# A change to a kernel

A Trainium2 kernel in Tile. Each change is traced through the code before it is run; then its result is given, and at the end why.

## The inputs

From the reference program:

~~~python
kernel_name = 'mk_hybrid_d1_jaxref_r4_9c7f5c'
~~~

The reference program's inputs, by name, type and shape:

~~~text
L0_attn_a_x: float32 [2, 1024, 512]
L0_attn_a_Wq: float32 [512, 512]
L0_attn_a_bq: float32 [512]
L0_attn_a_Wk: float32 [512, 512]
L0_attn_a_bk: float32 [512]
L0_attn_a_Wv: float32 [512, 512]
L0_attn_a_bv: float32 [512]
L0_attn_a_Wbeta: float32 [512, 4]
L0_attn_a_bbeta: float32 [4]
L0_attn_a_Walpha: float32 [512, 4]
L0_attn_a_balpha: float32 [4]
L0_attn_b_W_q: float32 [512, 512]
L0_attn_b_W_k: float32 [512, 512]
L0_attn_b_W_v: float32 [512, 512]
L0_attn_b_W_o: float32 [512, 512]
L0_ffn_wq_gate: int32 [1408, 512]
L0_ffn_s_gate: float32 [1408]
L0_ffn_wq_up: int32 [1408, 512]
L0_ffn_s_up: float32 [1408]
L0_ffn_wq_down: int32 [512, 1408]
L0_ffn_s_down: float32 [512]
~~~

## The kernel

This version passes the check below. Lines that stand in the diff are not repeated here, as marked.

~~~python
# ... lines 1 to 5 stand in the diff
from concourse.masks import make_identity
from concourse._compat import with_exitstack
F32 = mybir.dt.float32
F32R = mybir.dt.float32r
I32 = mybir.dt.int32
AF = mybir.ActivationFunctionType
ALU = mybir.AluOpType
AX = mybir.AxisListType
P = 128
D = 512
KD = D // P
T = 1024
NB = 2
NT = NB * T // P
H = 4
HID = 1408
KH = HID // P
ST = 4
NST = NT // ST
# ... lines 25 to 37 stand in the diff
    pp = ctx.enter_context(tc.tile_pool(name="psum", bufs=8, space=bass.MemoryType.PSUM))
    def psum(name):
        return pp.tile([P, 512], F32, tag="ps", name=name)
    ident = cp.tile([P, P], F32, name="ident")
    make_identity(nc, ident)
    ones = cp.tile([P, P], F32, name="ones")
    nc.gpsimd.memset(ones, 1.0)
    le = cp.tile([P, P], F32, name="le")
    nc.gpsimd.affine_select(
        out=le, in_=ones, compare_op=ALU.is_ge, fill=0.0, base=0, pattern=[[1, P]], channel_multiplier=-1
# ... lines 48 to 66 stand in the diff
        nc.tensor.matmul(ps, lhs_lo, rhs_hi, start=False, stop=last)
    def new_xT(name):
# ... lines 69 to 76 stand in the diff
        mv = mp.tile([P, 2], F32, tag="mv", name=f"mv_{name}")
        nc.vector.bn_aggr(mv, bn)
        ve = mp.tile([P, 1], F32, tag="ve", name=f"ve_{name}")
        nc.vector.tensor_scalar(ve, mv[:, 1:2], EPS, None, ALU.add)
        rs = mp.tile([P, 1], F32, tag="rs", name=f"rs_{name}")
# ... lines 82 to 169 stand in the diff
            zb, za = z[:, :, 0:4], z[:, :, 4:8]
            e = sm([2, ST, 4], "e")
            nc.vector.scalar_tensor_tensor(e[:, 0], zb, -1.0, zb, ALU.mult, ALU.max)
            nc.vector.tensor_scalar(e[:, 1], za, -87.0, None, ALU.max)
            nc.scalar.activation(e, e, AF.Exp, scale=-1.0)
            u = sm([2, ST, 4], "u")
            nc.vector.tensor_scalar(u, e, 1.0, None, ALU.add)
            r = sm([2, ST, 4], "r")
            nc.vector.reciprocal(r, u)
            la = sm([ST, 4], "la")
            nc.vector.tensor_scalar(la, r[:, 1], 1e-6, None, ALU.add)
            nc.scalar.activation(la, la, AF.Ln)
            lu = sm([ST, 4], "lu")
            nc.scalar.activation(lu, u[:, 0], AF.Ln)
            c = sm([ST, 4], "c")
            nc.vector.scalar_tensor_tensor(c, u[:, 0], 1.0, e[:, 0], ALU.subtract, ALU.subtract)
            nc.vector.tensor_tensor(c, c, r[:, 0], ALU.mult)
# ... lines 187 to 207 stand in the diff
                mm3(
                    ps,
                    w[:, h * P : (h + 1) * P],
                    w[:, 512 + h * P : 512 + (h + 1) * P],
                    xh[:, k, :],
                    xl[:, k, :],
                    k == 0,
# ... lines 215 to 244 stand in the diff
                ps = psum(f"p{nm}{t}")
# ... lines 246 to 257 stand in the diff
            s1 = mp.tile([P, H], F32, tag="s1", name=f"s1{t}")
# ... lines 259 to 265 stand in the diff
                nc.vector.tensor_tensor(s2, s1, ec[:, 1, i, :], ALU.mult)
                kw = tl("kw", t)
                nc.gpsimd.tensor_tensor(kw, kf, s2.unsqueeze(2).to_broadcast([P, H, P]), ALU.mult)
            kva[t] = kb, kw, v
        def scores(t):
            st, i = divmod(t, ST)
            kb, kw, v = kva[t]
            pkT = psum(f"pkT{t}").rearrange("p (h c) -> p h c", h=H)
# ... lines 274 to 280 stand in the diff
                for h in range(H):
                    nc.tensor.matmul(pd[:, h, :], kw[:, h, :], v[:, h, :], start=True, stop=True)
                new = tl("state", t, pool=a3)
                if t % NC == 0:
                    nc.vector.tensor_copy(new, pd)
                else:
                    old = tl("sdec", t)
                    nc.gpsimd.tensor_tensor(
                        old, sta[t], ec[:, 2, i, :].unsqueeze(2).to_broadcast([P, H, P]), ALU.mult
                    )
                    nc.vector.tensor_tensor(new, pd, old, ALU.add)
                sta[t + 1] = new
            if t > 0:
                chunk_out(t - 1)
            pS = psum(f"pS{t}").rearrange("p (h c) -> p h c", h=H)
            for h in range(H):
                nc.tensor.matmul(pS[:, h, :], kT[:, h, :], qTa[st][:, h, bass.ts(i, P)], start=True, stop=True)
            at = tl("at", t)
            nc.vector.tensor_tensor(at, pS, deca[t], ALU.mult)
            ata[t] = at
        def chunk_out(t):
            st, i = divmod(t, ST)
            v = kva[t][2]
            ec = sca[st][1]
            xr = xp.tile([P, D], F32, tag="xres", name=f"xra{t}")
            nc.sync.dma_start(out=xr, in_=x_in[t * P : (t + 1) * P, :])
            xr3 = xr.rearrange("p (h c) -> p h c", h=H)
            pl = psum(f"pl{t}").rearrange("p (h c) -> p h c", h=H)
            for h in range(H):
                nc.tensor.matmul(pl[:, h, :], ata[t][:, h, :], v[:, h, :], start=True, stop=True)
            nc.vector.tensor_tensor(xr3, pl, xr3, ALU.add)
            if t % NC > 0:
                pg = psum(f"pg{t}").rearrange("p (h c) -> p h c", h=H)
                for h in range(H):
                    nc.tensor.matmul(
                        pg[:, h, :], qTa[st][:, h, bass.ts(i, P)], sta[t][:, h, :], start=True, stop=True
                    )
                for h in range(H):
                    nc.vector.scalar_tensor_tensor(
# ... lines 320 to 382 stand in the diff
                    for s in range(2):
                        ps = psum(f"pgu{nm}{st}_{j}_{s}")
                        for k in range(KD):
                            w = wgu[j][:, s * 512 + k * P : s * 512 + (k + 1) * P]
                            nc.tensor.matmul(ps, w, xh[:, k, :], start=k == 0, stop=False)
                            nc.tensor.matmul(ps, w, xl[:, k, :], start=False, stop=k == KD - 1)
                        pgu.append(ps)
                    sg = fp.tile([P, 512], F32, tag="sg", name=f"sg{nm}{st}_{j}")
                    nc.scalar.activation(sg, pgu[0], AF.Silu, scale=sg_s[:, j : j + 1])
                    hh = f1.tile([P, 512], F32R, tag="hh", name=f"hh{nm}{st}_{j}")
                    hl = f1.tile([P, 512], F32R, tag="hl", name=f"hl{nm}{st}_{j}")
# ... lines 394 to 425 stand in the diff
            xh, xl = xT
            qh = b1.tile([P, KD, 512], F32R, tag="qh", name=f"qh{name}")
            ql = b1.tile([P, KD, 512], F32R, tag="ql", name=f"ql{name}")
            for m in range(KD):
                ps = psum(f"pqb{name}_{m}")
                for k in range(KD):
                    mm3(
                        ps,
                        wm[k][:, m * P : (m + 1) * P],
                        wm[k][:, 512 + m * P : 512 + (m + 1) * P],
                        xh[:, k, :],
                        xl[:, k, :],
                        k == 0,
                        k == KD - 1,
                    )
                split(qh[:, m, :], ql[:, m, :], ps)
            return qh, ql
        def scores_b(b, i):
            t = b * NK + i
            qh, ql = qTs[b, i // ST]
            cs = bass.ts(i % ST, P)
            pS = []
            mx = mp.tile([P, 2], F32, tag="mx", name=f"mx{t}")
            for s in range(2):
                xh, xl = xTs[b, s]
                ps = psum(f"psc{t}_{s}")
                for k in range(KD):
                    mm3(ps, qh[:, k, cs], ql[:, k, cs], xh[:, k, :], xl[:, k, :], k == 0, k == KD - 1)
                nc.vector.tensor_reduce(mx[:, s : s + 1], ps, AX.X, ALU.max)
                pS.append(ps)
            nm = mp.tile([P, 1], F32, tag="nm", name=f"nm{t}")
            nc.vector.tensor_tensor(nm, mx[:, 0:1], mx[:, 1:2], ALU.max)
            nc.vector.tensor_scalar(nm, nm, -SC, None, ALU.mult)
            pe = bp.tile([P, T], F32, tag="pe", name=f"pe{t}")
            rs = mp.tile([P, 2], F32, tag="rsum", name=f"rsum{t}")
            for s in range(2):
                nc.scalar.activation(
                    pe[:, s * 512 : (s + 1) * 512],
                    pS[s],
                    AF.Exp,
                    bias=nm,
                    scale=SC,
                    accum_out=rs[:, s : s + 1],
                )
            ri = mp.tile([P, 1], F32, tag="ri", name=f"ri{t}")
            nc.vector.tensor_tensor(ri, rs[:, 0:1], rs[:, 1:2], ALU.add)
            nc.vector.reciprocal(ri, ri)
            pes[t] = pe, ri
        def probs_T(b, i):
            t = b * NK + i
            pe, ri = pes[t]
            pts = []
            for s in range(2):
                ps = psum(f"ppt{t}_{s}").rearrange("p (k c) -> p k c", k=4)
                for k in range(4):
                    nc.tensor.transpose(ps[:, k, :], pe[:, (s * 4 + k) * P : (s * 4 + k + 1) * P], ident)
                th = bp.tile([P, 4, P], F32R, tag=f"pth{s}", name=f"pth{t}_{s}")
                tlo = bp.tile([P, 4, P], F32R, tag=f"ptl{s}", name=f"ptl{t}_{s}")
                split(th, tlo, ps)
                pts.append((th, tlo))
            ptT[t] = pts, ri
        def out_b(b, i):
            t = b * NK + i
            pts, ri = ptT[t]
            xr = xp.tile([P, D], F32, tag="xres", name=f"xrb{t}")
            nc.sync.dma_start(out=xr, in_=x2[t])
            po = psum(f"pob{t}")
            for k in range(NK):
                th, tlo = pts[k // 4]
                mm3(po, th[:, k % 4, :], tlo[:, k % 4, :], vs[b, k][0], vs[b, k][1], k == 0, k == NK - 1)
            nc.vector.scalar_tensor_tensor(xr, po, ri, xr, ALU.mult, ALU.add)
            nc.sync.dma_start(out=x3[t], in_=xr)
        def v_tile(b, kt):
            xh, xl = xTs[b, kt // ST]
            cs = bass.ts(kt % ST, P)
            ps = psum(f"pvb{b}_{kt}")
            for k in range(KD):
                w = wvo[k]
                mm3(ps, xh[:, k, cs], xl[:, k, cs], w[:, 0:512], w[:, 512:1024], k == 0, k == KD - 1)
            h_ = b1.tile([P, 512], F32R, tag=f"vh{kt}", name=f"vh{b}_{kt}")
            l_ = b1.tile([P, 512], F32R, tag=f"vl{kt}", name=f"vl{b}_{kt}")
# ... lines 507 to 527 stand in the diff
            for i in range(NK):
                if i + 1 < NK:
# ... lines 530 to 543 stand in the diff
    c = np.ascontiguousarray
    n = {k: np.asarray(v) for k, v in i.items()}
    def hid_cols(w):
        return w.T.reshape(KD, P, KH, P).transpose(2, 1, 0, 3)
    return {
        "x": c(n[A + "x"].reshape(NB * T, D)),
        "Wq": c(n[A + "Wq"]),
# ... lines 551 to 560 stand in the diff
        "Wo": c(n[B + "W_o"]),
        "wgu": c(
# ... lines 563 to 571 stand in the diff
    import concourse.tile as _tile
    from concourse import mybir as _mybir
    from concourse.bass_utils import run_bass_kernel_spmd as _run
    nc = _bacc.Bacc("TRN2", target_bir_lowering=False, num_devices=1)
    arrays, args = {}, {}
    for name, v in _layouts(inputs).items():
        arrays[f"in_{name}"] = v
        args[name] = nc.dram_tensor(
            f"in_{name}", v.shape, _mybir.dt.from_np(v.dtype), kind="ExternalInput"
        ).ap()
    o = nc.dram_tensor("out_0", (NB * T, D), F32, kind="ExternalOutput").ap()
    with _tile.TileContext(nc, schedule_with_timeline_sim=True) as tc:
        hybrid_block_kernel(tc, args, o)
    r = _run(nc, [arrays], core_ids=[0])
    return r.results[0]["out_0"].reshape(NB, T, D)
~~~

## The check

Each version is built for the chip and then run in the instruction-level simulator with its race detector on. The run must end, and the outputs must be finite and agree with the reference within bounds. A version can fail by a data race, a semaphore race, a deadlock, NaN or inf, wrong values, a read of memory that it has not written, or a refusal by the build. The simulator fills memory that was never written with NaN and refuses most reads of bytes that still belong to an earlier tile. Tile gives a tile its slot at its first write; tiles of one tag take their slots in the order in which the code first writes them, while other ready work may be reordered; a deadlock over slots is found when the kernel is built.

## Change 1, to the kernel above

~~~diff
--- before.py
+++ after.py
@@ -1,5 +1,5 @@
 import math
-from contextlib import ExitStack
+from contextlib import ExitStack, nullcontext
 import concourse.bass as bass
 import concourse.tile as tile
 from concourse import mybir
@@ -25,13 +25,15 @@
 NC = T // P
 EPS = 1e-5
 ZERO_POINT = 128.0
+WARM = 8
 @with_exitstack
 def hybrid_block_kernel(ctx: ExitStack, tc: tile.TileContext, a, out):
     nc = tc.nc
     cp = ctx.enter_context(tc.tile_pool(name="const", bufs=1))
     wp = ctx.enter_context(tc.tile_pool(name="weights", bufs=12))
-    sp = ctx.enter_context(tc.tile_pool(name="stage", bufs=2))
+    sp = ctx.enter_context(tc.tile_pool(name="stage", bufs=4))
     xp = ctx.enter_context(tc.tile_pool(name="x", bufs=2))
+    yp = ctx.enter_context(tc.tile_pool(name="y", bufs=1))
     tp = ctx.enter_context(tc.tile_pool(name="xT", bufs=3))
     mp = ctx.enter_context(tc.tile_pool(name="small", bufs=4))
     dp = ctx.enter_context(tc.tile_pool(name="dram", bufs=1, space=bass.MemoryType.DRAM))
@@ -48,19 +50,27 @@
     )
     gt = cp.tile([P, P], F32, name="gt")
     nc.vector.tensor_tensor(gt, ones, le, ALU.subtract)
-    gt_r = cp.tile([P, P], F32R, name="gt_r")
-    nc.vector.tensor_copy(gt_r, gt)
+    fold_f = cp.tile([48, 8], F32, name="fold_f")
+    nc.vector.tensor_reduce(
+        fold_f, ident[0:48, 0:64].rearrange("p (a b c) -> p c a b", a=2, b=4)[:, :, :, 0:2], AX.XY, ALU.add
+    )
+    fold = cp.tile([48, 8], F32R, name="fold")
+    nc.vector.tensor_copy(fold, fold_f)
     mhalf = cp.tile([P, 1], F32, name="mhalf")
     nc.gpsimd.memset(mhalf, -0.5)
-    def split(hi, lo, src):
+    def split(hi, lo, src, eng=None):
         nc.scalar.copy(hi, src)
-        nc.vector.tensor_tensor(lo, src, hi.bitcast(F32), ALU.subtract)
-    def load_split(tag, src_ap, name):
-        stg = sp.tile([P, 1024], F32, tag="stg", name=f"stg_{name}")
-        nc.sync.dma_start(out=stg[:, 0:512], in_=src_ap)
+        (eng or nc.vector).tensor_tensor(lo, src, hi.bitcast(F32), ALU.subtract)
+    def load_split(tag, src_ap, name, eng=None):
+        stg = sp.tile([P, 512], F32, tag="stg", name=f"stg_{name}")
+        nc.sync.dma_start(out=stg, in_=src_ap)
         w = wp.tile([P, 1024], F32R, tag=tag, name=name)
-        split(w[:, 0:512], w[:, 512:1024], stg[:, 0:512])
+        split(w[:, 0:512], w[:, 512:1024], stg, eng)
         return w
+    def load_codes(dst, src_ap, name):
+        stg = sp.tile([P, 512], I32, tag="stg", name=f"stg_{name}")
+        nc.sync.dma_start(out=stg, in_=src_ap)
+        nc.gpsimd.tensor_scalar(dst, stg, -ZERO_POINT, 1.0, ALU.add, ALU.mult)
     def mm3(ps, lhs_hi, lhs_lo, rhs_hi, rhs_lo, first, last):
         nc.tensor.matmul(ps, lhs_hi, rhs_hi, start=first, stop=False)
         nc.tensor.matmul(ps, lhs_hi, rhs_lo, start=False, stop=False)
@@ -69,8 +79,8 @@
         xh = tp.tile([P, KD, 512], F32R, tag="xh", name=f"xh_{name}")
         xl = tp.tile([P, KD, 512], F32R, tag="xl", name=f"xl_{name}")
         return xh, xl
-    def layernorm_T(src, xT, i, name):
-        xin = xp.tile([P, D], F32, tag="xin", name=f"xin_{name}")
+    def layernorm(src, name, tag="xin"):
+        xin = xp.tile([P, D], F32, tag=tag, name=f"xin_{name}")
         nc.sync.dma_start(out=xin, in_=src)
         bn = mp.tile([P, 6], F32, tag="bn", name=f"bn_{name}")
         nc.vector.bn_stats(bn, xin)
@@ -82,88 +92,128 @@
         nc.gpsimd.tensor_tensor(rs, ve, mhalf, ALU.pow)
         xn = xp.tile([P, D], F32, tag="xn", name=f"xn_{name}")
         nc.vector.tensor_scalar(xn, xin, mv[:, 0:1], rs, ALU.subtract, ALU.mult)
+        return xn
+    def layernorm_T(src, xT, i, name, tag="xin"):
+        xn = layernorm(src, name, tag)
         ps = psum(f"pxT_{name}").rearrange("p (k c) -> p k c", k=KD)
         for k in range(KD):
             nc.tensor.transpose(ps[:, k, :], xn[:, k * P : (k + 1) * P], ident)
         xh, xl = xT
         cs = bass.ts(i, P)
         split(xh[:, :, cs], xl[:, :, cs], ps)
-    bq_s = cp.tile([P, H], F32, name="bq_s")
-    bk_b = cp.tile([P, D], F32, name="bk_b")
-    bv_b = cp.tile([P, D], F32, name="bv_b")
-    bab_b = cp.tile([P, 2 * H], F32, name="bab_b")
-    sg_s = cp.tile([P, KH], F32, name="sg_s")
-    su_s = cp.tile([P, KH], F32, name="su_s")
-    sd_b = cp.tile([P, D], F32, name="sd_b")
+    cols = cp.tile([P, H + 2 * KH], F32, name="cols")
+    bq_s, sg_s, su_s = cols[:, 0:H], cols[:, H : H + KH], cols[:, H + KH : H + 2 * KH]
+    rows = cp.tile([P, 3 * D + 2 * H], F32, name="rows")
+    bk_b, bv_b, sd_b = (rows[:, n * D : (n + 1) * D] for n in range(3))
+    bab_b = rows[:, 3 * D : 3 * D + 2 * H]
     def load_consts():
-        nc.sync.dma_start(out=bq_s, in_=a["bq"])
-        nc.sync.dma_start(out=bk_b, in_=a["bk"].partition_broadcast(P))
-        nc.sync.dma_start(out=bv_b, in_=a["bv"].partition_broadcast(P))
-        nc.sync.dma_start(out=bab_b, in_=a["bab"].partition_broadcast(P))
-        nc.sync.dma_start(out=sg_s, in_=a["sg"])
-        nc.sync.dma_start(out=su_s, in_=a["su"])
-        nc.sync.dma_start(out=sd_b, in_=a["sd"].partition_broadcast(P))
+        nc.sync.dma_start(out=cols, in_=a["cols"])
+        nc.sync.dma_start(out=rows, in_=a["rows"].partition_broadcast(P))
     x_in = a["x"]
     x1 = [dp.tile([P, D], F32, tag=f"x1_{t}", name=f"x1_{t}") for t in range(NT)]
     x2 = [dp.tile([P, D], F32, tag=f"x2_{t}", name=f"x2_{t}") for t in range(NT)]
     x3 = [dp.tile([P, D], F32, tag=f"x3_{t}", name=f"x3_{t}") for t in range(NT)]
+    cl_d = [dp.tile([16, P], F32, tag=f"cl_{g}", name=f"cl_{g}") for g in range(NST)]
+    vo_d = [dp.tile([P, 1024], F32, tag=f"vo_{k}", name=f"vo_{k}") for k in range(KD)]
     m_d = [dp.tile([P, 1024], F32, tag=f"m_{k}", name=f"m_{k}") for k in range(KD)]
-    vo_d = [dp.tile([P, 1024], F32, tag=f"vo_{k}", name=f"vo_{k}") for k in range(KD)]
-    def weight_product(pool, lhsT_d, rhs_d, dst, name):
-        lw, rw = [], []
+    def weight_product(lhsT_d, rhs_d, name):
+        ps = [psum(f"p{name}{m}") for m in range(KD)]
         for k in range(KD):
-            lw.append(load_split("w4", lhsT_d[k * P : (k + 1) * P, :], f"{name}l{k}"))
-            rw.append(load_split("w4", rhs_d[k * P : (k + 1) * P, :], f"{name}r{k}"))
-        for m in range(KD):
-            ps = psum(f"p{name}{m}")
-            for k in range(KD):
+            lw = load_split("w4", lhsT_d[k * P : (k + 1) * P, :], f"{name}l{k}")
+            rw = load_split("w4", rhs_d[k * P : (k + 1) * P, :], f"{name}r{k}", nc.gpsimd)
+            for m in range(KD):
                 mm3(
-                    ps,
-                    lw[k][:, m * P : (m + 1) * P],
-                    lw[k][:, 512 + m * P : 512 + (m + 1) * P],
-                    rw[k][:, 0:512],
-                    rw[k][:, 512:1024],
+                    ps[m],
+                    lw[:, m * P : (m + 1) * P],
+                    lw[:, 512 + m * P : 512 + (m + 1) * P],
+                    rw[:, 0:512],
+                    rw[:, 512:1024],
                     k == 0,
                     k == KD - 1,
                 )
-            w = pool.tile([P, 1024], F32R, tag="wsp", name=f"{name}s{m}")
-            split(w[:, 0:512], w[:, 512:1024], ps)
-            nc.sync.dma_start(out=dst[m], in_=w.bitcast(F32))
+            yield ps
+    def spill(pool, tag, ps, dst, name):
+        for m in range(KD):
+            hi, lo = (pool.tile([P, 512], F32R, tag=tag, name=f"{name}{m}_{j}") for j in range(2))
+            split(hi, lo, ps[m])
+            nc.sync.dma_start(out=dst[m][:, 0:512], in_=hi.bitcast(F32))
+            nc.sync.dma_start(out=dst[m][:, 512:1024], in_=lo.bitcast(F32))
+    lnT, lnY = {}, {}
+    def ln_step(src, nm, st, i):
+        if i < ST:
+            if i == 0:
+                lnY[nm, st] = yp.tile([P, 4, KD, ST, 32], F32, tag="y", name=f"y_{nm}{st}")
+            t = st * ST + i
+            xn = layernorm(src[t], f"{nm}{t}")
+            nc.vector.transpose(
+                lnY[nm, st][:, :, :, i, :], xn.rearrange("p (k b q) -> p b k q", k=KD, b=4)
+            )
+        if i == ST - 1:
+            y = lnY.pop((nm, st))
+            xh, xl = lnT[nm, st] = new_xT(f"{nm}{st}")
+            xf = xl.bitcast(F32).rearrange("p k (i b q) -> p (k i) b q", i=ST, b=4)
+            for b in range(4):
+                for c in range(4):
+                    nc.sync.dma_start(
+                        out=xf[32 * b : 32 * (b + 1), :, c, :],
+                        in_=y[32 * c : 32 * (c + 1), b].rearrange("p k i q -> p (k i) q"),
+                    )
+        if i == ST:
+            xh, xl = lnT[nm, st]
+            for k in range(KD):
+                split(xh[:, k, :], xl[:, k, :], xl[:, k, :].bitcast(F32))
     with ExitStack() as actx:
         ap = actx.enter_context(tc.tile_pool(name="attn_a", bufs=2))
         a1 = actx.enter_context(tc.tile_pool(name="attn_a1", bufs=1))
         a3 = actx.enter_context(tc.tile_pool(name="attn_a3", bufs=3))
-        xTa, sca, qTa, kva, ata, deca, sta = {}, {}, {}, {}, {}, {}, {}
+        normed = {}
+        xTa, aba, gta, sca, qTa, kva, ata, deca, sta = {}, {}, {}, {}, {}, {}, {}, {}, {}
         wqkv = {}
-        wab = a1.tile([P, KD, 16], F32R, name="wab")
+        wab = a1.tile([P, KD, 48], F32R, name="wab")
         def load_wab():
-            stg = sp.tile([P, 1024], F32, tag="stg", name="stg_ab")
-            abs_ = stg[:, 0 : KD * 8].rearrange("p (k c) -> p k c", k=KD)
-            nc.sync.dma_start(out=abs_, in_=a["Wab"].rearrange("(k p) c -> p k c", p=P))
-            split(wab[:, :, 0:8], wab[:, :, 8:16], abs_)
+            stg = sp.tile([P, 512], F32, tag="stg", name="stg_ab")
+            ab = stg[:, 0 : KD * 8].rearrange("p (k c) -> p k c", k=KD)
+            nc.sync.dma_start(out=ab, in_=a["Wab"].rearrange("(k p) c -> p k c", p=P))
+            for c in (0, 32):
+                split(wab[:, :, c : c + 8], wab[:, :, c + 8 : c + 16], ab)
+            nc.vector.tensor_scalar(
+                wab[:, :, 16:32], ident[:, 0 : KD * 16].rearrange("p (k c) -> p k c", k=KD), 0.0, None, ALU.mult
+            )
         def load_wqkv(nm):
-            wqkv[nm] = [load_split("w4", a[nm][k * P : (k + 1) * P, :], f"{nm}{k}") for k in range(KD)]
+            wqkv[nm] = [
+                load_split("w4", a[nm][k * P : (k + 1) * P, :], f"{nm}{k}", nc.gpsimd if k % 2 else None)
+                for k in range(KD)
+            ]
+        xa = [x_in[t * P : (t + 1) * P, :] for t in range(NT)]
         def ln_tile(t):
             st, i = divmod(t, ST)
             if i == 0:
                 xTa[st] = new_xT(f"a{st}")
-            layernorm_T(x_in[t * P : (t + 1) * P, :], xTa[st], i, f"a{t}")
-        def gates(st):
+            tag = "xres" if t < 8 and t % 4 > 1 else "xin"
+            layernorm_T(xa[t], xTa[st], i, f"a{t}", tag)
+        def gate_proj(st):
             xh, xl = xTa[st]
             pab = psum(f"pab{st}")
+            for k in range(KD):
+                nc.tensor.matmul(pab[0:48, :], wab[:, k, :], xh[:, k, :], start=k == 0, stop=False)
+                nc.tensor.matmul(pab[0:48, :], wab[:, k, :], xl[:, k, :], start=False, stop=k == KD - 1)
+            ab = ap.tile([48, 512], F32R, tag="ab", name=f"ab{st}")
+            nc.scalar.copy(ab, pab[0:48, :])
+            nc.vector.tensor_tensor(ab[32:48, :], pab[32:48, :], ab[32:48, :].bitcast(F32), ALU.subtract)
+            aba[st] = ab
+        def gates(st):
+            ab = aba[st]
+            pz = psum(f"pz{st}")
             for i in range(ST):
-                cs = bass.ts(i, P)
-                o = pab[:, i * 8 : (i + 1) * 8]
-                for k in range(KD):
-                    mm3(
-                        o, xh[:, k, cs], xl[:, k, cs], wab[:, k, 0:8], wab[:, k, 8:16], k == 0, k == KD - 1
-                    )
+                nc.tensor.matmul(
+                    pz[:, i * 8 : (i + 1) * 8], ab[:, bass.ts(i, P)], fold, start=True, stop=True
+                )
             def sm(shape, nm, dt=F32):
                 return a3.tile([P] + shape, dt, tag=nm, name=f"{nm}_{st}")
             z = sm([ST, 8], "z")
             nc.vector.tensor_tensor(
                 z,
-                pab[:, 0 : ST * 8].rearrange("p (i c) -> p i c", i=ST),
+                pz[:, 0 : ST * 8].rearrange("p (i c) -> p i c", i=ST),
                 bab_b.unsqueeze(1).to_broadcast([P, ST, 8]),
                 ALU.add,
             )
@@ -187,21 +237,35 @@
             nc.vector.tensor_tensor(lu, lu, c, ALU.subtract)
             beta = sm([ST, 4], "beta")
             nc.vector.scalar_tensor_tensor(beta, zb, 0.0, lu, ALU.max, ALU.add)
-            la_h = sm([ST, 4], "la_h", F32R)
-            la_l = sm([ST, 4], "la_l", F32R)
-            nc.vector.tensor_copy(la_h, la)
-            nc.vector.tensor_tensor(la_l, la, la_h.bitcast(F32), ALU.subtract)
+            gta[st] = beta, la
+        def decays(st):
+            beta, la = gta[st]
             pcum = psum(f"pcum{st}")
             la2 = la.rearrange("p i h -> p (i h)")
-            for n, m in enumerate((le, gt, ones)):
+            for n, m in enumerate((le, gt)):
                 nc.tensor.matmul(pcum[:, n * 16 : (n + 1) * 16], m, la2, start=True, stop=True)
-            ec = sm([3, ST, 4], "ec")
-            nc.scalar.activation(ec.rearrange("p n i h -> p (n i h)"), pcum[:, 0:48], AF.Exp)
-            sca[st] = beta, ec, la_h, la_l
+            ec = a3.tile([P, 3, ST, 4], F32, tag="ec", name=f"ec_{st}")
+            ecf = ec.rearrange("p n i h -> p (n i h)")
+            nc.scalar.activation(ecf[:, 0:32], pcum[:, 0:32], AF.Exp)
+            ncl = a3.tile([P, 16], F32, tag="ncl", name=f"ncl_{st}")
+            nc.vector.tensor_scalar(ncl, pcum[:, 0:16], -1.0, None, ALU.mult)
+            nc.vector.tensor_tensor(ecf[:, 32:48], pcum[:, 16:32], ncl, ALU.subtract)
+            nc.scalar.activation(ecf[:, 32:48], ecf[:, 32:48], AF.Exp)
+            sca[st] = beta, ec, ncl
+        def decay_rows(st):
+            ncl = sca[st][2]
+            pr = psum(f"pr{st}")
+            nc.tensor.transpose(pr[0:16, 0:P], ncl, ident)
+            clr = ap.tile([16, P], F32, tag="clr", name=f"clr_{st}")
+            nc.vector.tensor_copy(clr, pr[0:16, 0:P])
+            nc.sync.dma_start(out=cl_d[st], in_=clr)
         def q_head(st, h):
             xh, xl = xTa[st]
             if h == 0:
+                gate_proj(st)
                 qTa[st] = ap.tile([P, H, 512], F32, tag="qT", name=f"qT{st}")
+            if h == 3 and st > 0:
+                decay_rows(st)
             ps = psum(f"pq{st}_{h}")
             for k in range(KD):
                 w = wqkv["Wq"][k]
@@ -215,30 +279,37 @@
                     k == KD - 1,
                 )
             nc.scalar.activation(qTa[st][:, h, :], ps, AF.Identity, bias=bq_s[:, h : h + 1])
+            if h == 1:
+                gates(st)
+            if h == 2 and st > 0:
+                decays(st)
         def tl(nm, t, dt=F32, pool=None):
             return (pool or ap).tile([P, H, P], dt, tag=nm, name=f"{nm}{t}")
         def decay(t):
             st, i = divmod(t, ST)
-            _, _, la_h, la_l = sca[st]
-            parg = psum(f"parg{t}")
-            ms = []
-            for j, l in enumerate((la_h, la_l)):
-                m = tl(f"m{j}", t, F32R)
-                nc.gpsimd.tensor_tensor(
-                    m,
-                    le.unsqueeze(1).to_broadcast([P, H, P]),
-                    l[:, i, :].bitcast(F32).unsqueeze(2).to_broadcast([P, H, P]),
-                    ALU.mult,
-                )
-                nc.tensor.matmul(parg, gt_r, m.rearrange("p h c -> p (h c)"), start=j == 0, stop=j == 1)
+            ncl = sca[st][2]
+            row = tl("row", t)
+            nc.sync.dma_start(
+                out=row.rearrange("p h c -> p (h c)"),
+                in_=cl_d[st][i * H : (i + 1) * H, :].rearrange("h c -> (h c)").partition_broadcast(P),
+            )
+            nc.gpsimd.affine_select(
+                out=row,
+                in_=row,
+                compare_op=ALU.is_ge,
+                fill=1e30,
+                base=0,
+                pattern=[[0, H], [1, P]],
+                channel_multiplier=-1,
+            )
             dec = tl("dec", t)
-            nc.scalar.activation(dec.rearrange("p h c -> p (h c)"), parg, AF.Exp)
-            nc.gpsimd.tensor_tensor(dec, dec, le.unsqueeze(1).to_broadcast([P, H, P]), ALU.mult)
+            for h in range(H):
+                n = i * H + h
+                nc.scalar.activation(dec[:, h, :], row[:, h, :], AF.Exp, bias=ncl[:, n : n + 1], scale=-1.0)
             deca[t] = dec
         def kv_tile(t):
             st, i = divmod(t, ST)
             xh, xl = xTa[st]
-            beta, ec, _, _ = sca[st]
             cs = bass.ts(i, P)
             kv = []
             for nm, b in (("Wk", bk_b), ("Wv", bv_b)):
@@ -246,12 +317,17 @@
                 for k in range(KD):
                     w = wqkv[nm][k]
                     mm3(ps, xh[:, k, cs], xl[:, k, cs], w[:, 0:512], w[:, 512:1024], k == 0, k == KD - 1)
-                o = tl(f"s{nm}", t, pool=a3)
+                o = tl(f"s{nm}", t, pool=a3 if nm == "Wv" else ap)
                 nc.vector.tensor_tensor(o.rearrange("p h d -> p (h d)"), ps, b, ALU.add)
                 kv.append(o)
-            kf, v = kv
+            kva[t] = kv
+        def k_norm(t, after=None):
+            st, i = divmod(t, ST)
+            beta, ec, _ = sca[st]
+            kf, v = kva[t]
             sq = tl("sq", t)
-            nc.scalar.activation(sq, kf, AF.Square)
+            with tc.issue_after(after) if after is not None else nullcontext():
+                squared = nc.scalar.activation(sq, kf, AF.Square).ins
             ss = mp.tile([P, H], F32, tag="ss", name=f"ss{t}")
             nc.vector.tensor_reduce(ss, sq, AX.X, ALU.add)
             nc.vector.tensor_scalar(ss, ss, 1e-24, None, ALU.max)
@@ -259,7 +335,8 @@
             nc.gpsimd.tensor_tensor(s1, ss, mhalf.to_broadcast([P, H]), ALU.pow)
             nc.vector.tensor_tensor(s1, s1, beta[:, i, :], ALU.mult)
             kb = tl("kb", t)
-            nc.vector.tensor_tensor(kb, kf, s1.unsqueeze(2).to_broadcast([P, H, P]), ALU.mult)
+            scaled = nc.vector.tensor_tensor(kb, kf, s1.unsqueeze(2).to_broadcast([P, H, P]), ALU.mult).ins
+            normed[t] = squared, scaled
             kw = None
             if t % NC < NC - 1:
                 s2 = mp.tile([P, H], F32, tag="s2", name=f"s2{t}")
@@ -274,7 +351,9 @@
             for h in range(H):
                 nc.tensor.transpose(pkT[:, h, :], kb[:, h, :], ident)
             kT = tl("kT", t)
-            nc.scalar.copy(kT, pkT)
+            copied = nc.scalar.copy(kT, pkT).ins
+            if t + 1 < NT:
+                k_norm(t + 1, copied)
             if kw is not None:
                 ec = sca[st][1]
                 pd = psum(f"pd{t}").rearrange("p (h c) -> p h c", h=H)
@@ -320,63 +399,75 @@
                         xr3[:, h, :], pg[:, h, :], ec[:, 0, i, h : h + 1], xr3[:, h, :], ALU.mult, ALU.add
                     )
             nc.sync.dma_start(out=x1[t], in_=xr)
-        with tc.tile_pool(name="prep", bufs=2) as pool:
-            weight_product(pool, a["WqT"], a["WkT"], m_d, "M")
-            for t in range(4):
+        pw = psum("warm")
+        for i in range(WARM):
+            nc.tensor.matmul(pw[:, 0:P], ones, ones, start=i == 0, stop=i == WARM - 1)
+        prep = weight_product(a["WqT"], a["WkT"], "M")
+        for k in range(KD):
+            pm = next(prep)
+            for t in ((0,), (1, 2), (3,), ())[k]:
                 ln_tile(t)
-            weight_product(pool, a["WvT"], a["Wo"], vo_d, "V")
-            load_wab()
-            load_consts()
+        load_wab()
+        load_consts()
         load_wqkv("Wq")
-        gates(0)
+        spill(ap, "sWk", pm, m_d, "M")
         for i in range(4):
+            q_head(0, i)
             ln_tile(4 + i)
-            q_head(0, i)
-            if i == 1:
-                load_wqkv("Wk")
-                load_wqkv("Wv")
-            if i == 2:
-                decay(0)
+        load_wqkv("Wk")
+        load_wqkv("Wv")
         kv_tile(0)
-        gates(1)
+        decays(0)
+        k_norm(0)
+        decay_rows(0)
+        decay(0)
+        ln_at = {}
+        for src, nm, g, its in (
+            (xa, "a", 2, (0, 0, 1, 1, 2)),
+            (xa, "a", 3, (2, 3, 4, 5, 7)),
+            (x1, "f", 0, (8, 9, 10, 11, 14)),
+        ):
+            for i, t in enumerate(its):
+                ln_at.setdefault(t, []).append((src, nm, g, i))
         for t in range(NT):
-            if t + 8 < NT:
-                ln_tile(t + 8)
-                if t % ST == ST - 1:
-                    gates(t // ST + 2)
-            if t + 4 < NT:
-                q_head(*divmod(t + 4, ST))
             if t + 1 < NT:
                 kv_tile(t + 1)
                 decay(t + 1)
+            if t + 4 < NT:
+                q_head(*divmod(t + 4, ST))
             scores(t)
+            with ExitStack() as late:
+                for ins in normed.get(t + 1, ()):
+                    late.enter_context(tc.issue_after(ins))
+                for step in ln_at.get(t, ()):
+                    ln_step(*step)
+                    if step[1] == "a":
+                        xTa[step[2]] = lnT.get(step[1:3])
+            if t == NT - 2:
+                prep = weight_product(a["WvT"], a["Wo"], "V")
+            if t >= NT - 2:
+                next(prep)
+        next(prep)
         chunk_out(NT - 1)
-    def ffn(src, dst, nm):
+        spill(a3, "state", next(prep), vo_d, "V")
+    def ffn(src, dst, nm, after):
         with ExitStack() as fctx:
             fp = fctx.enter_context(tc.tile_pool(name=f"ffn{nm}", bufs=2))
             f1 = fctx.enter_context(tc.tile_pool(name=f"ffn1{nm}", bufs=KH))
             wgu, wd = [], []
             for j in range(KH):
-                stg = sp.tile([P, 1024], I32, tag="stg", name=f"stg_gu{nm}{j}")
-                nc.sync.dma_start(out=stg, in_=a["wgu"][j])
                 w = wp.tile([P, 1024], F32R, tag="w4", name=f"wgu{nm}{j}")
-                nc.gpsimd.tensor_scalar(w, stg, -ZERO_POINT, 1.0, ALU.add, ALU.mult)
+                for s in range(2):
+                    cs = bass.ts(s, 512)
+                    load_codes(w[:, cs], a["wgu"][j][:, cs], f"gu{nm}{j}_{s}")
                 wgu.append(w)
             for j in range(KH):
-                stg = sp.tile([P, 1024], I32, tag="stg", name=f"stg_d{nm}{j}")
-                nc.sync.dma_start(out=stg[:, 0:512], in_=a["wd"][j])
                 w = f1.tile([P, 512], F32R, tag="wd", name=f"wd{nm}{j}")
-                nc.gpsimd.tensor_scalar(w, stg[:, 0:512], -ZERO_POINT, 1.0, ALU.add, ALU.mult)
+                load_codes(w, a["wd"][j], f"d{nm}{j}")
                 wd.append(w)
-            def ln_st(st):
-                xT = new_xT(f"{nm}{st}")
-                for i in range(ST):
-                    t = st * ST + i
-                    layernorm_T(src[t], xT, i, f"{nm}{t}")
-                return xT
-            nxt = ln_st(0)
             for st in range(NST):
-                xh, xl = nxt
+                xh, xl = lnT[nm, st]
+                steps = list(after) if st == NST - 1 else [(src, nm, st + 1, i) for i in range(ST + 1)]
                 hT = []
                 for j in range(KH):
                     pgu = []
@@ -394,32 +485,41 @@
                     nc.vector.scalar_tensor_tensor(sg, pgu[1], su_s[:, j : j + 1], sg, ALU.mult, ALU.mult)
                     split(hh, hl, sg)
                     hT.append((hh, hl))
-                if st + 1 < NST:
-                    nxt = ln_st(st + 1)
+                    if steps and (len(steps) > 1 or j == KH - 1):
+                        ln_step(*steps.pop(0))
                 for i in range(ST):
+                    for step in steps:
+                        ln_step(*step)
+                    steps = []
                     t = st * ST + i
                     cs = bass.ts(i, P)
                     xr = xp.tile([P, D], F32, tag="xres", name=f"xr{nm}{t}")
                     nc.sync.dma_start(out=xr, in_=src[t])
-                    ps = psum(f"po{nm}{t}")
-                    for j in range(KH):
-                        hh, hl = hT[j]
-                        nc.tensor.matmul(ps, hh[:, cs], wd[j], start=j == 0, stop=False)
-                        nc.tensor.matmul(ps, hl[:, cs], wd[j], start=False, stop=j == KH - 1)
                     o = fp.tile([P, 512], F32, tag="o", name=f"o{nm}{t}")
-                    nc.vector.tensor_tensor(o, ps, sd_b, ALU.mult)
-                    nc.gpsimd.tensor_tensor(xr, o, xr, ALU.add)
-                    nc.sync.dma_start(out=dst[t], in_=xr)
-    ffn(x1, x2, "f")
+                    last = nm == "g" and t == NT - 1
+                    for ds in [slice(0, 256), slice(256, 512)] if last else [slice(0, 512)]:
+                        ps = psum(f"po{nm}{t}_{ds.start}")[:, ds]
+                        for j in range(KH):
+                            hh, hl = hT[j]
+                            nc.tensor.matmul(ps, hh[:, cs], wd[j][:, ds], start=j == 0, stop=False)
+                            nc.tensor.matmul(ps, hl[:, cs], wd[j][:, ds], start=False, stop=j == KH - 1)
+                        nc.vector.tensor_tensor(o[:, ds], ps, sd_b[:, ds], ALU.mult)
+                        add = nc.vector if last else nc.gpsimd
+                        add.tensor_tensor(xr[:, ds], o[:, ds], xr[:, ds], ALU.add)
+                        if last:
+                            nc.sync.dma_start(out=dst[t][:, ds], in_=xr[:, ds])
+                    if not last:
+                        nc.sync.dma_start(out=dst[t], in_=xr)
+    ffn(x1, x2, "f", [(x2, "b", g, i) for g in range(2) for i in range(ST)] + [(x2, "b", g, ST) for g in range(2)])
     SC = 1.0 / math.sqrt(D)
     NK = T // P
     with ExitStack() as bctx:
         bp = bctx.enter_context(tc.tile_pool(name="attn_b", bufs=2))
         b1 = bctx.enter_context(tc.tile_pool(name="attn_b1", bufs=1))
         wm, wvo = [], []
-        for dst, d in ((wm, m_d), (wvo, vo_d)):
+        for dst, d, n in ((wm, m_d, "wm"), (wvo, vo_d, "wvo")):
             for k in range(KD):
-                w = wp.tile([P, 1024], F32R, tag="w4", name=f"wb{len(dst)}_{d is m_d}")
+                w = wp.tile([P, 1024], F32R, tag="w4", name=f"{n}{k}")
                 nc.sync.dma_start(out=w.bitcast(F32), in_=d[k])
                 dst.append(w)
         def q_proj(xT, name):
@@ -507,21 +607,17 @@
             split(h_, l_, ps)
             vs[b, kt] = h_, l_
         xTs, qTs, pes, ptT, vs = {}, {}, {}, {}, {}
-        def ln_half(b, s):
-            xTs[b, s] = new_xT(f"b{b}_{s}")
-            for i in range(ST):
-                t = b * NK + s * ST + i
-                layernorm_T(x2[t], xTs[b, s], i, f"b{t}")
-        ln_half(0, 0)
-        ln_half(0, 1)
         for b in range(NB):
+            if b == 0:
+                xTs[0, 0], xTs[0, 1] = lnT["b", 0], lnT["b", 1]
             qTs[b, 0] = q_proj(xTs[b, 0], f"{b}_0")
             if b > 0:
                 out_b(b - 1, NK - 1)
             for kt in range(4):
                 v_tile(b, kt)
             if b > 0:
-                ln_half(b, 1)
+                ln_step(x2, "b", 2 * b + 1, 4)
+            xTs[b, 1] = lnT["b", 2 * b + 1]
             scores_b(b, 0)
             for kt in range(4, 8):
                 v_tile(b, kt)
@@ -530,14 +626,21 @@
                     scores_b(b, i + 1)
                 if i == 2:
                     qTs[b, 1] = q_proj(xTs[b, 1], f"{b}_1")
-                if i == 4 and b + 1 < NB:
-                    ln_half(b + 1, 0)
+                nxt = (x2, "b", 2 * b + 2) if b + 1 < NB else (x3, "g", 0)
+                if i < 4:
+                    ln_step(*nxt, i)
+                if i == 6:
+                    ln_step(*nxt, 4)
+                    if b + 1 < NB:
+                        xTs[b + 1, 0] = lnT["b", 2 * b + 2]
+                if b + 1 < NB and i >= 4:
+                    ln_step(x2, "b", 2 * b + 3, i - 4)
                 probs_T(b, i)
                 if i > 0:
                     out_b(b, i - 1)
         out_b(NB - 1, NK - 1)
     out_t = [out[t * P : (t + 1) * P, :] for t in range(NT)]
-    ffn(x3, out_t, "g")
+    ffn(x3, out_t, "g", [])
 def _layouts(i):
     import numpy as np
     A, B, F = "L0_attn_a_", "L0_attn_b_", "L0_ffn_"
@@ -551,10 +654,19 @@
         "Wk": c(n[A + "Wk"]),
         "Wv": c(n[A + "Wv"]),
         "Wab": c(np.concatenate([n[A + "Wbeta"], n[A + "Walpha"]], axis=1)),
-        "bq": c(n[A + "bq"].reshape(H, P).T),
-        "bk": c(n[A + "bk"]),
-        "bv": c(n[A + "bv"]),
-        "bab": c(np.concatenate([n[A + "bbeta"], n[A + "balpha"]])),
+        "cols": c(
+            np.concatenate(
+                [
+                    n[A + "bq"].reshape(H, P).T,
+                    n[F + "s_gate"].reshape(KH, P).T,
+                    n[F + "s_up"].reshape(KH, P).T,
+                ],
+                axis=1,
+            )
+        ),
+        "rows": c(
+            np.concatenate([n[A + "bk"], n[A + "bv"], n[F + "s_down"], n[A + "bbeta"], n[A + "balpha"]])
+        ),
         "WqT": c(n[B + "W_q"].T),
         "WkT": c(n[B + "W_k"].T),
         "WvT": c(n[B + "W_v"].T),
@@ -563,9 +675,6 @@
             np.stack([hid_cols(n[F + "wq_gate"]), hid_cols(n[F + "wq_up"])], axis=2).reshape(KH, P, 1024)
         ),
         "wd": c(n[F + "wq_down"].T.reshape(KH, P, D)),
-        "sg": c(n[F + "s_gate"].reshape(KH, P).T),
-        "su": c(n[F + "s_up"].reshape(KH, P).T),
-        "sd": c(n[F + "s_down"]),
     }
 def kernel(**inputs):
     import concourse.bacc as _bacc
~~~

### Trace

**Step 1. Diff, hunk by hunk.**
- Import of `nullcontext`; `WARM = 8`; `stage` goes to bufs=4 with 2 KiB tiles; new pool `y`, bufs=1.
- `gt_r` goes; `fold_f`, `fold` [48,8] come; `split` and `load_split` take an engine; `load_codes` is new.
- `layernorm` is separated from `layernorm_T`; constants are packed into `cols` and `rows`.
- New DRAM tiles `cl_d[0..3]`, each [16,P] with its own tag.
- `weight_product` becomes a generator holding four PSUM tiles; `spill` and `ln_step` are new.
- `wab` grows to 48 columns; `gate_proj`, `gates`, `decays`, `decay_rows` replace the old gates.
- `q_head` calls those at h = 0, 1, 2, 3; `decay` reads `cl_d` by DMA; `k_norm` leaves `kv_tile`.
- The main loop order changes; ffn and attention B take their norms through `ln_step`; `_layouts` follows.

**Step 2. Space.** In bytes per partition, 32-byte rounding: const 8448, weights 49152, stage 8192, x 12288, y 8192, xT 49152, small 11 tags × 4 × 32 = 1408. The sum is 136832. Attention A adds 2 × 29184 + 768 + 3 × 5120 = 74496, giving 211328. FFN adds 11 × 6144 + 8192 = 75776, giving 212608. The Trainium skill's SBUF page puts usable space at about 208 KiB, which is 212992. It fits by only a few hundred bytes, so a small unseen reserve would matter, but none is printed.

**Step 3. Gate arithmetic.** Does `fold` sum the right rows? Column index is a·32 + b·8 + c with b limited to 0 and 1, so rows 0–15 and 32–47 fold to c. `wab` columns 0–7 and 32–39 are the high part, 8–15 and 40–47 the low part, 16–31 zero. `ab` rows 0–15 hold the rounded product and rows 32–47 become the remainder by `pab[32:48, :]` minus its rounding. Rows 16–31 are written as zero products. The sum is the full projection.

**Step 4. Decay arithmetic.** `pcum` columns 0–15 hold the prefix sum, 16–31 the suffix. `ncl` is minus the prefix, and suffix minus `ncl` is the total, as the third `ones` product was. In `decay`, exp(−row + ncl_p) is exp(cl_c − cl_p), and where c < p the fill of 1e30 gives exp of a huge negative number, zero. The formula agrees with the old one, given that `row` holds valid data.

**Step 5. Who writes `cl_d` before `decay` reads it?** The only writer is `nc.sync.dma_start(out=cl_d[st], in_=clr)` in `decay_rows(st)`. The reader is `in_=cl_d[st][i * H : (i + 1) * H, :]` in `decay(t)`.

For st = 0 the prologue runs `decays(0)`, `k_norm(0)`, `decay_rows(0)`, `decay(0)`. The write comes first.

For st > 0 the calls sit in `q_head`: `if h == 2 and st > 0: decays(st)` and `if h == 3 and st > 0: decay_rows(st)`. The loop body runs `kv_tile(t + 1)`, `decay(t + 1)`, and after them `q_head(*divmod(t + 4, ST))`.

- t = 0: `decay(1)` reads `cl_d[0]`; then `q_head(1, 0)`.
- t = 1: `decay(2)`; then `q_head(1, 1)`, with `gates(1)`.
- t = 2: `decay(3)`; then `q_head(1, 2)`, with `decays(1)`, which sets `sca[1]`.
- t = 3: `decay(4)`, st = 1, i = 0: `sca[1]` exists, so Python does not stop; the DMA reads rows 0–3 of `cl_d[1]`. Only afterwards does `q_head(1, 3)` call `decay_rows(1)`.

Is there an earlier writer of those bytes? `cl_d[1]` has its own tag `cl_1`, and nothing else in the printed code names it. So the read at t = 3 precedes the first write in program order. A dependency tracker working from that order would make the later write wait for the read, not the reverse. The same occurs at t = 7 with `cl_d[2]` and at t = 11 with `cl_d[3]`.

The tile at that read has never been written. If such a read were let through, NaN would reach `row`, then `dec[:, h, :]` and the output; `affine_select` only replaces c < p.

**Step 6. Transposed norm.** `nc.vector.transpose` acts on 32×32 blocks, as the skill's VectorE page says. So y[32c+q, b, k, i, p'] is xn[32c+p', 128k+32b+q]. The DMA moves y[32c.., b] to xf[32b.., (k i), c, :], placing feature 128k+32b+q on partition 32b+q and token 32c+p' in its column. That is the wanted transpose, with all 16 pairs (b, c) covered.

**Step 7. `xT` rotation, three buffers.** Order is a0, a1, a2, a3, f0–f3, b0–b3, g0–g3. a3 is first written at t = 5 in a0's slot, last read by `kv_tile(3)` at t = 2. f0 at t = 11 follows a1, last read by `kv_tile(7)` at t = 6. b3 at i = 7 of b = 0 follows b0, last read by `scores_b(0, 7)` at i = 6. `y` has one buffer, and each group's steps 0–3 finish before the next group starts. No cycle appears.

**Step 8. Step lists in ffn.** With 5 steps, j = 0..3 pop four and j = 10 pops the last. With 10, j = 0..8 pop nine and j = 10 the last. `lnT` is complete when the next group needs it.

**Step 9. Held PSUM and weights.** Four of eight banks are held by `prep`; the rest serve short tiles. At t = 14 the V weights take Wq's four slots, last used at t = 11, and later Wk's, last used at t = 14. This closes.

**Step 10. Weighing.** The fault of Step 5 holds on every schedule: `cl_d[1]` is read by `decay(4)` before `decay_rows(1)` is even issued. It should be met as a read of never-written memory. A NaN further on is among the lesser ways for the same fault to show. The space margin of Step 2 is a minor doubt. The forecast is a failure by unwritten memory.

Verdict before the run: it reads memory that it has not written, or goes out of bounds (chance of passing: 4 in 100).

### Result

The version produced NaN or inf.

~~~text
NonfiniteError: cl_1_149 has 65536 nan elements, 100%
~~~

## Trying a fix

Step 5 found this fault. `cl_1_149` is `cl_d[1]`, read by `decay(4)` at t = 3 before `decay_rows(1)`; 65536 is its broadcast read, 128 partitions times 4 × 128 elements. Moving `decay(t + 1)` behind `q_head` also mends t = 7 and t = 11.

~~~diff
--- before.py
+++ after.py
@@ -433,7 +433,8 @@
             if t + 1 < NT:
                 kv_tile(t + 1)
-                decay(t + 1)
             if t + 4 < NT:
                 q_head(*divmod(t + 4, ST))
+            if t + 1 < NT:
+                decay(t + 1)
             scores(t)
             with ExitStack() as late:
~~~

At t = 3, 7 and 11 `decay_rows` now writes `cl_d[1]`, `cl_d[2]` and `cl_d[3]` before `decay(t + 1)` reads them, so Tile makes each read wait for its write. `decay` takes no PSUM, and `row` and `dec` keep their order and still precede `scores(t + 1)`; no space is added. A later fault in the transposed norms or the V product may have been hidden, but none shows in the code. Chance of passing: 86 in 100.

The patched version passed the check.

The run confirms that moving `decay(t + 1)` behind `q_head` cures the fault; the patched version was not run on a chip. All stages stay. What it gives up is code order: the row load, mask and exponentials of `decay(t + 1)` now come after the projection of `q_head`. Calling `decay_rows(st)` right after `decays(st)`, at h = 2, would instead put each write a trip earlier, ahead of its first read; no run tested that.

## Why change 1 failed

The deciding rule, borne out by the two runs: Tile derives its waits from the order in which the code writes the accesses, so a read placed before the first write cannot wait for it.

The kernel before the change had no DRAM round trip for the decays: it built them from `la_h` and `la_l`, which `gates` had set.

On a chip (not run) the failing code would load whatever bytes that DRAM held as decay rows, so results could be wrong there too.

The trace in hindsight. Step 5 decided it: cause, tile and trip are right. The symptom ranking in step 10 is false: "It should be met as a read of never-written memory", with NaN among "lesser ways". The run reported the NaN itself, at the DRAM source of that read, as a nonfinite error.

Step 9 is inexact in one point: each `next(prep)` loads two weights, so the V weights take two of Wq's slots at t = 14 and the other two at t = 15; its conclusion stands. The space doubt of step 2 is settled: the failing version built and ran, and the patched version keeps its pools and passed. The patched version showed no second fault.

To carry over. When a value is rerouted through a tile, here one in DRAM, and its producer is tucked into a staged helper, run the loop by hand to the first trip of the next group and check that the write stands before the read in code order. Expect the NaN fill to be reported at the DMA's source when that read is of unwritten float32 DRAM.
